# A change to a kernel

A Trainium2 kernel in raw Bass. Each change is traced through the code before it is run; then its result is given, and at the end why.

## The inputs

From the reference program:

~~~python
kernel_name = 'mk_sandwich_d2_jaxref_r8_f7cb27'
~~~

The reference program's inputs, by name, type and shape:

~~~text
L0_attn_x: float32 [16, 512, 128]
L0_attn_ln_g: float32 [128]
L0_attn_ln_b: float32 [128]
L0_attn_W_hidden: float32 [128, 512]
L0_attn_b_hidden: float32 [512]
L0_attn_W_qk: float32 [128, 128]
L0_attn_b_qk: float32 [128]
L0_attn_os_gamma: float32 [2, 128]
L0_attn_os_beta: float32 [2, 128]
L0_attn_W_out: float32 [256, 128]
L0_attn_b_out: float32 [128]
L0_ffn_W_r: float32 [128, 128]
L0_ffn_W_k: float32 [128, 128]
L0_ffn_W_v: float32 [128, 128]
L0_ffn_mu_r: float32 [128]
L0_ffn_mu_k: float32 [128]
L1_attn_Wq: float32 [128, 128]
L1_attn_Wk: float32 [128, 128]
L1_attn_Wv: float32 [128, 128]
L1_attn_Wo: float32 [128, 128]
L1_ffn_gamma_x: float32 [128]
L1_ffn_gamma_slot: float32 [128]
L1_ffn_slot_embeds: float32 [8, 64, 128]
L1_ffn_w1: float32 [128, 512]
L1_ffn_w2: float32 [512, 128]
~~~

## The kernel

This version passes the check below. Parts that the changes do not touch are left out, as marked.

~~~python
from contextlib import ExitStack
import numpy as np
import concourse.bass as bass
from concourse import mybir
from concourse.alu_op_type import AluOpType as ALU
F32 = mybir.dt.float32
BF16 = mybir.dt.bfloat16
ACT = mybir.ActivationFunctionType
AXX = mybir.AxisListType.X
P = 128
B = 16
N = 512
T = N // P
D = 128
HID = 256
NH, DH = 16, 8
HH = NH // 2
E_T = 512
# ... lines 19 to 26 left out
def live(b):
    return not isinstance(b, int) or 0 <= b < B
def upto(engine, sem, value):
    if not isinstance(value, int) or value > 0:
        engine.wait_ge(sem, value)
def run_steps(engine, step, first, loop_from, loop_to, last):
    for s in range(first, loop_from):
        step(s, s % 2)
    with engine.Fori(0, (loop_to - loop_from) // 2) as pair:
        for k in range(2):
            step(2 * pair + (loop_from + k), (loop_from + k) % 2)
    for s in range(loop_to, last):
        step(s, s % 2)
# ... lines 40 to 61 left out
        self.ps = ctx.enter_context(nc.psum_tensor("ps", [P, 8, N], F32))
        self.ident = self.sb("ident", [P, P])
        self.ident_bf = self.sb("ident_bf", [P, P], BF16)
        self.eps = self.sb("eps", [P, T])
        self.minus_half = self.sb("minus_half", [P, T])
        self.minus_one = self.sb("minus_one", [P, T])
    def sb(self, name, shape, dtype=F32):
        return self.ctx.enter_context(self.nc.sbuf_tensor(name, shape, dtype))
    def sem(self, name):
        return self.ctx.enter_context(self.nc.semaphore(name))
# ... lines 72 to 74 left out
    def sb(self, name, shape, dtype=F32):
        return self.ctx.enter_context(self.nc.sbuf_tensor(f"{self.prefix}_{name}", shape, dtype))
    def sem(self, name):
        handle = self.nc.alloc_semaphore(name=f"{self.prefix}_{name}")
        self.sems.append(handle)
        return handle
# ... lines 81 to 83 left out
class Stats:
    def __init__(self, layer, name, with_shift=False):
# ... lines 86 to 95 left out
        self.rstd_done = layer.sem(f"{name}_rstd_done")
# ... lines 97 to 99 left out
def take_moments(core, dve, st, src, b):
    nc = core.nc
    for t in range(T):
        nc.vector.bn_stats(st.stats[:, t, :], src(t)).then_inc(st.stats_done, 1)
    dve.wait_ge(st.stats_done, T * b + T)
    dve.sem_inc(core.tick, 1)
    for t in range(T):
        last = nc.vector.bn_aggr(st.moments[:, t, :], st.stats[:, t, :])
    last.then_inc(st.moments_done, 1)
def take_rstd(core, pool, st, b):
    nc = core.nc
    pool.wait_ge(st.moments_done, b + 1)
    nc.gpsimd.tensor_tensor(st.shifted[:, :], st.moments[:, :, 1], core.eps[:, :],
                            ALU.add).then_inc(st.shifted_done, 1)
    pool.wait_ge(st.shifted_done, 2 * b + 1 if st.with_shift else b + 1)
    nc.gpsimd.tensor_tensor(st.rstd[:, :], st.shifted[:, :], core.minus_half[:, :],
                            ALU.pow).then_inc(st.rstd_done, 1)
def take_shift(core, pool, st, b):
    nc = core.nc
    nc.gpsimd.tensor_tensor(st.minus_mean[:, :], st.moments[:, :, 0], core.minus_one[:, :],
                            ALU.mult).then_inc(st.shifted_done, 1)
    pool.wait_ge(st.shifted_done, 2 * b + 2)
    pool.wait_ge(st.rstd_done, b + 1)
    nc.gpsimd.tensor_tensor(st.shift[:, :], st.minus_mean[:, :], st.rstd[:, :],
                            ALU.mult).then_inc(st.shift_done, 1)
def normalize_act(nc, st, dst, src):
    for t in range(T):
        last = nc.scalar.activation(dst(t), src(t), ACT.Identity, bias=st.shift[:, t:t + 1],
                                    scale=st.rstd[:, t:t + 1])
    return last
def normalize(nc, st, dst, src):
    for t in range(T):
        last = nc.vector.tensor_scalar(dst(t), src(t), st.moments[:, t, 0:1], st.rstd[:, t:t + 1],
                                       ALU.subtract, ALU.mult)
    return last
# ... lines 135 to 137 left out
        L = Layer(core, "setup", ctx)
# ... lines 139 to 150 left out
def gated_attention(core):
    nc, dram, x, ps = core.nc, core.dram, core.x, core.ps
    with ExitStack() as ctx:
        L = Layer(core, "gau", ctx)
# ... lines 155 to 176 left out
        ln_x, ln_a, ln_y = Stats(L, "ln_x"), Stats(L, "ln_a"), Stats(L, "ln_y")
        weights_in = L.sem("weights_in")
        x_in = [L.sem("x_in_even"), L.sem("x_in_odd")]
        a_ok, n2_ok, a_bias_ok = L.sem("a_ok"), L.sem("n2_ok"), L.sem("a_bias_ok")
# ... lines 181 to 186 left out
        out_mm, y_ok, z_ok, x_ok = L.sem("out_mm"), L.sem("y_ok"), L.sem("z_ok"), L.sem("x_ok")
        BK_NT, BK_VALUE, BK_GATE, BK_SCORE = 0, 1, 3, 5
        BK_QK, BK_ATTN, BK_OUT = 0, 5, 7
# ... lines 190 to 201 left out
        with nc.Block() as block:
# ... lines 203 to 215 left out
            def _(dve):
                dve.wait_ge(weights_in, W_IN)
                def step(s, u):
                    g, f, gu, fu = s + 2, s + 1, u, 1 - u
# ... lines 220 to 233 left out
                    if live(g):
                        dve.wait_ge(ln_x.rstd_done, g + 1)
                        upto(dve, a_bias_ok, g - 1)
                        normalize(nc, ln_x, lambda t: a[:, gu, t, :], lambda t: x[:, g, t, :]).then_inc(a_ok, 1)
# ... lines 238 to 246 left out
                    if live(g):
                        dve.wait_ge(a_ok, g + 1)
                        take_moments(core, dve, ln_a, lambda t: a[:, gu, t, :], g)
                    if live(s):
                        dve.wait_ge(gate_ok, s + 1)
                        upto(dve, out_mm, s)
                        for j in range(2):
                            dve.wait_ge(attn_mm, 2 * s + j + 1)
                            nc.vector.tensor_tensor(gatedT[:, j, :], ps[:, BK_ATTN + j, :], gateT[:, u, j, :],
                                                    ALU.mult).then_inc(gated_ok, 1)
                    if live(g):
                        dve.wait_ge(ln_a.rstd_done, g + 1)
                        upto(dve, nT_mm, g)
                        normalize(nc, ln_a, lambda t: n2[:, t, :], lambda t: a[:, gu, t, :]).then_inc(n2_ok, 1)
                    if live(s):
                        dve.wait_ge(out_mm, s + 1)
                        dve.wait_ge(a_bias_ok, s + 1)
                        upto(dve, z_ok, s)
                        nc.vector.tensor_tensor(y[:, :, :], ps[:, BK_OUT, :].rearrange("p (t d) -> p t d", t=T),
                                                a_bias[:, u, :, :], ALU.add).then_inc(y_ok, 1)
                        dve.wait_ge(y_ok, s + 1)
                        take_moments(core, dve, ln_y, lambda t: y[:, t, :], s)
                        dve.wait_ge(ln_y.rstd_done, s + 1)
                        upto(dve, x_ok, s)
                        normalize(nc, ln_y, lambda t: z[:, t, :], lambda t: y[:, t, :]).then_inc(z_ok, 1)
                run_steps(dve, step, -2, 1, 13, B)
            @block.gpsimd
            def _(pool):
                pool.wait_ge(weights_in, W_IN)
                def step(s, u):
                    g, f, gu, fu = s + 2, s + 1, u, 1 - u
                    if live(f):
                        pool.wait_ge(a_ok, f + 1)
                        upto(pool, y_ok, f - 1)
                        nc.gpsimd.tensor_tensor(
                            a_bias[:, fu, :, :], a[:, fu, :, :], b_out[:, :].unsqueeze(1).broadcast_to([P, T, D]),
                            ALU.add).then_inc(a_bias_ok, 1)
# ... lines 284 to 286 left out
                    if live(f):
                        pool.wait_ge(qk_act_ok, f + 1)
                        upto(pool, score_mm, 3 * f)
                        nc.gpsimd.tensor_tensor(q_aff[:, :], qk_act[:, :], os_gamma[:, 0:1].broadcast_to([P, N]),
                                                ALU.mult).then_inc(q_aff_ok, 1)
                        pool.wait_ge(q_aff_ok, 2 * f + 1)
                        nc.gpsimd.tensor_tensor(q_aff[:, :], q_aff[:, :], os_beta[:, 0:1].broadcast_to([P, N]),
                                                ALU.add).then_inc(q_aff_ok, 1)
                        pool.wait_ge(q_aff_ok, 2 * f + 2)
                        nc.gpsimd.tensor_tensor(qT[:, :], q_aff[:, :], inv_pos[:, :], ALU.mult)
                        nc.gpsimd.tensor_scalar(kT[:, :], qk_act[:, :], os_gamma[:, 1:2], os_beta[:, 1:2],
                                                ALU.mult, ALU.add).then_inc(qk_ok, 1)
                    if live(s):
                        take_rstd(core, pool, ln_y, s)
                        pool.wait_ge(z_ok, s + 1)
                        pool.sem_inc(core.tick, 1)
                        nc.gpsimd.tensor_tensor(x[:, s, :, :], x[:, s, :, :], z[:, :, :], ALU.add).then_inc(x_ok, 1)
                run_steps(pool, step, -2, 1, 13, B)
            @block.scalar
            def _(act):
                act.wait_ge(weights_in, W_IN)
                def step(s, u):
                    f, fu = s + 1, 1 - u
                    if live(f):
                        act.wait_ge(nT_mm, f + 1)
                        nc.scalar.activation(nT[:, :], ps[:, BK_NT, :], ACT.Identity, bias=ln_b,
                                             scale=ln_g).then_inc(nT_ok, 1)
                    if live(s):
                        upto(act, attn_mm, 2 * s)
                        for bank, w in ((0, N), (1, N), (2, width(2))):
                            act.wait_ge(relu_ok, 3 * s + bank + 1)
                            nc.scalar.activation(prob[:, bank, 0:w], relu[:, bank, 0:w],
                                                 ACT.Square).then_inc(prob_ok, 1)
                    if live(f):
                        act.wait_ge(value_pre_ok, f + 1)
                        upto(act, attn_mm, 2 * (f - 1))
                        nc.scalar.activation(value[:, fu, :, :], value_pre[:, :, :], ACT.Silu).then_inc(value_ok, 1)
                        upto(act, gated_ok, 2 * (f - 1))
                        act.wait_ge(gate_mm, f + 1)
                        for j in range(2):
                            last = nc.scalar.activation(gateT[:, fu, j, :], ps[:, BK_GATE + j, :], ACT.Silu,
                                                        bias=b_gate[:, j:j + 1])
                        last.then_inc(gate_ok, 1)
                        act.wait_ge(qk_mm, f + 1)
                        upto(act, qk_ok, f)
                        nc.scalar.activation(qk_act[:, :], ps[:, BK_QK, :], ACT.Silu,
                                             bias=b_qk).then_inc(qk_act_ok, 1)
                run_steps(act, step, -2, 1, 13, B)
            @block.tensor
            def _(pe):
                pe.wait_ge(weights_in, W_IN)
                def step(s, u):
                    f, fu = s + 1, 1 - u
# ... lines 340 to 377 left out
                    if live(s):
# ... lines 379 to 384 left out
                        last.then_inc(out_mm, 1)
                run_steps(pe, step, -2, 1, 13, B)
        L.free_semaphores()
def channel_mix(core):
    nc, dram, x, ps = core.nc, core.dram, core.x, core.ps
    with ExitStack() as ctx:
        L = Layer(core, "mix", ctx)
# ... lines 392 to 401 left out
        ln_x, ln_y = Stats(L, "ln_x", with_shift=True), Stats(L, "ln_y", with_shift=True)
        weights_in, zero_ok = L.sem("weights_in"), L.sem("zero_ok")
        a_ok, aT_mm, aT_ok = L.sem("a_ok"), L.sem("aT_mm"), L.sem("aT_ok")
# ... lines 405 to 407 left out
        out_mm, y_ok, z_ok, x_ok = L.sem("out_mm"), L.sem("y_ok"), L.sem("z_ok"), L.sem("x_ok")
# ... lines 409 to 412 left out
        with nc.Block() as block:
# ... lines 414 to 418 left out
            def _(dve):
                nc.vector.memset(aT[:, 0:1], 0.0).then_inc(zero_ok, 1)
                def step(s, u):
                    m, g = s + 4, s + 2
                    if live(g):
                        dve.wait_ge(aT_ok, g + 1)
                        upto(dve, mixed_ok, 2 * g)
                        nc.vector.tensor_tensor(step_aT[:, :], aT[:, 1:1 + N], aT[:, 0:N],
                                                ALU.subtract).then_inc(step_ok, 1)
                        dve.wait_ge(step_ok, g + 1)
                        upto(dve, k_mm, g)
                        nc.vector.scalar_tensor_tensor(mixed_k[:, :], step_aT[:, :], mu_k, aT[:, 0:N],
                                                       ALU.mult, ALU.add).then_inc(mixed_ok, 1)
                        upto(dve, r_mm, g)
                        nc.vector.scalar_tensor_tensor(mixed_r[:, :], step_aT[:, :], mu_r, aT[:, 0:N],
                                                       ALU.mult, ALU.add).then_inc(mixed_ok, 1)
                    if live(m):
                        upto(dve, ln_x.shift_done, m)
                        take_moments(core, dve, ln_x, lambda t: x[:, m, t, :], m)
                    if live(s):
                        dve.wait_ge(out_mm, s + 1)
                        dve.wait_ge(r_ok, s + 1)
                        upto(dve, z_ok, s - 1)
                        nc.vector.tensor_tensor(y[:, u, :, :], ps[:, BK_OUT, :].rearrange("p (t d) -> p t d", t=T),
                                                r[:, u, :, :], ALU.mult).then_inc(y_ok, 1)
                        dve.wait_ge(y_ok, s + 1)
                        upto(dve, ln_y.shift_done, s)
                        take_moments(core, dve, ln_y, lambda t: y[:, u, t, :], s)
# ... lines 447 to 452 left out
            def _(pool):
                def step(s, u):
                    h, p, done = s + 3, s - 1, s - 2
                    if live(h):
                        upto(pool, a_ok, h)
                        take_rstd(core, pool, ln_x, h)
                        take_shift(core, pool, ln_x, h)
                    if live(p):
                        upto(pool, z_ok, p)
                        take_rstd(core, pool, ln_y, p)
                        take_shift(core, pool, ln_y, p)
                    if live(done):
                        pool.wait_ge(z_ok, done + 1)
                        pool.sem_inc(core.tick, 1)
                        nc.gpsimd.tensor_tensor(x[:, done, :, :], x[:, done, :, :], z[:, :, :],
                                                ALU.add).then_inc(x_ok, 1)
                run_steps(pool, step, -3, 3, 11, B + 2)
            @block.scalar
            def _(act):
                def step(s, u):
                    h, g, f, done = s + 3, s + 2, s + 1, s - 2
                    if live(done):
                        act.wait_ge(ln_y.shift_done, done + 1)
                        upto(act, x_ok, done)
                        normalize_act(nc, ln_y, lambda t: z[:, t, :],
                                      lambda t: y[:, u, t, :]).then_inc(z_ok, 1)
                    if live(g):
                        act.wait_ge(aT_mm, g + 1)
                        upto(act, mixed_ok, 2 * g)
                        nc.scalar.copy(aT[:, 1:1 + N], ps[:, BK_AT, :]).then_inc(aT_ok, 1)
# ... lines 483 to 486 left out
                    if live(h):
                        act.wait_ge(ln_x.shift_done, h + 1)
                        upto(act, aT_mm, h)
                        normalize_act(nc, ln_x, lambda t: a[:, t, :], lambda t: x[:, h, t, :]).then_inc(a_ok, 1)
# ... lines 491 to 500 left out
            def _(pe):
                def step(s, u):
                    h, f = s + 3, s + 1
                    if live(f):
                        pe.wait_ge(mixed_ok, 2 * f + 1)
                        upto(pe, relu_ok, f)
                        nc.tensor.matmul(ps[:, BK_K, :], w_k[:, :], mixed_k[:, :], start=True,
                                         stop=True).then_inc(k_mm, 1)
                        pe.wait_ge(mixed_ok, 2 * f + 2)
                        upto(pe, r_ok, f)
                        for t in range(T):
                            last = nc.tensor.matmul(ps[:, BK_R, t * D:t * D + D], mixed_r[:, t * P:t * P + P],
                                                    w_r[:, :], start=True, stop=True)
                        last.then_inc(r_mm, 1)
                    if live(s):
                        pe.wait_ge(k_act_ok, s + 1)
                        upto(pe, y_ok, s)
                        for t in range(T):
                            last = nc.tensor.matmul(ps[:, BK_OUT, t * D:t * D + D], k_act[:, t * P:t * P + P],
                                                    w_v[:, :], start=True, stop=True)
                        last.then_inc(out_mm, 1)
                    if live(h):
                        pe.wait_ge(a_ok, h + 1)
                        upto(pe, aT_ok, h)
                        for t in range(T):
                            last = nc.tensor.transpose(ps[:, BK_AT, t * P:t * P + P], a[:, t, :], core.ident[:, :])
                        last.then_inc(aT_mm, 1)
# ... lines 528 to 553 left out
def causal_attention(core):
    nc, dram, x, ps = core.nc, core.dram, core.x, core.ps
    with ExitStack() as ctx:
        L = Layer(core, "att", ctx)
# ... lines 558 to 569 left out
        top = L.sb("top", [P, T, NH])
        top_parts = L.sb("top_parts", [P, 2, T, 2, HH], BF16)
        top_row = L.sb("top_row", [2 * HH, N], BF16)
# ... lines 573 to 577 left out
        ln_x, ln_y = Stats(L, "ln_x"), Stats(L, "ln_y")
        weights_in, made, ones_in = L.sem("weights_in"), L.sem("made"), L.sem("ones_in")
        v_made = L.sem("v_made")
        a_ok, aT_mm, aT_ok = L.sem("a_ok"), L.sem("aT_mm"), L.sem("aT_ok")
# ... lines 582 to 586 left out
        top_mm, top_ok, hi_ok, parts_ok = L.sem("top_mm"), L.sem("top_ok"), L.sem("hi_ok"), L.sem("parts_ok")
        row_mm, row_ok, row_in = L.sem("row_mm"), L.sem("row_ok"), L.sem("row_in")
# ... lines 589 to 591 left out
        o_T_mm, o_T_ok, out_mm, y_ok, z_ok, x_ok = (L.sem("o_T_mm"), L.sem("o_T_ok"), L.sem("out_mm"), L.sem("y_ok"),
                                                    L.sem("z_ok"), L.sem("x_ok"))
        BK_SCORE, BK_TOP, BK_ATTN, BK_SHARED = 0, 2, 6, 7
# ... lines 595 to 604 left out
        with nc.Block() as block:
            @block.sync
            def _(sp):
                def load_top_row(b, half, u):
                    sp.wait_ge(row_ok, 2 * b + half + 1)
                    sp.dma_start(q_stack[KS:KM, u, half * HH:half * HH + HH, :],
                                 top_row[:, :]).then_inc(row_in, 16)
# ... lines 612 to 619 left out
                def step(s, u):
                    g, m = s + 2, s + 1
                    if live(s):
                        load_top_row(s, 1, u)
                        sp.wait_ge(score_mm, SLOTS * (2 * s + 1))
                    if live(g):
                        load_stacks(g, 0, u)
                    if live(m):
                        load_top_row(m, 0, 1 - u)
                    if live(g):
                        if live(s):
                            sp.wait_ge(score_mm, SLOTS * (2 * s + 2))
                        load_stacks(g, 1, u)
# ... lines 633 to 639 left out
            def _(dve):
                def reduce_unit(m, n):
# ... lines 642 to 652 left out
                    r.then_inc(top_ok, 1)
                def split_top(m, half):
                    k = 2 * m + half
                    dve.wait_ge(top_ok, SLOTS * m + SLOTS // 2 * (half + 1))
                    upto(dve, row_mm, k - 1)
                    src = top[:, :, half * HH:half * HH + HH]
                    nc.vector.tensor_scalar(top_parts[:, half, :, 0, :], src, -1.0, None, ALU.mult).then_inc(hi_ok, 1)
# ... lines 660 to 663 left out
                def rotate(g, i):
# ... lines 665 to 667 left out
                    nc.vector.tensor_tensor(out[:, :], shared, table[:, :], ALU.mult).then_inc(rope_ok, 1)
                def normal_group(b, group):
# ... lines 670 to 672 left out
                    nc.vector.reciprocal(o_rsum[:, :, :], heads[:, :, :, DH]).then_inc(rsum_ok, 1)
# ... lines 674 to 676 left out
                    nc.vector.tensor_tensor(o[:, :, group * GH:group * GH + GH, :], heads[:, :, :, 0:DH],
                                            o_rsum[:, :, :].unsqueeze(3).broadcast_to([P, T, GH, DH]),
                                            ALU.mult).then_inc(o_ok, 1)
                def step(s, u):
                    l, g, m, p = s + 3, s + 2, s + 1, s - 1
                    for n in range(SLOTS):
# ... lines 683 to 692 left out
                        if live(p) and n == 10:
                            dve.wait_ge(y_ok, p + 1)
# ... lines 695 to 697 left out
                        if live(p) and n == 14:
                            dve.wait_ge(ln_y.rstd_done, p + 1)
                            upto(dve, x_ok, p)
                            normalize(nc, ln_y, lambda t: z[:, t, :], lambda t: y[:, t, :]).then_inc(z_ok, 1)
                        if live(l) and n == 12:
                            take_moments(core, dve, ln_x, lambda t: x[:, l, t, :], l)
                        if live(l) and n == 16:
                            dve.wait_ge(ln_x.rstd_done, l + 1)
                            upto(dve, aT_mm, l)
                            normalize(nc, ln_x, lambda t: a[:, t, :], lambda t: x[:, l, t, :]).then_inc(a_ok, 1)
# ... lines 708 to 716 left out
            def _(pool):
                def add_rotated(g, w):
# ... lines 719 to 721 left out
                    nc.gpsimd.tensor_tensor(full[:, :], by_cos[:, :], by_sin[:, :], ALU.add).then_inc(full_ok, 1)
# ... lines 723 to 748 left out
                def step(s, u):
                    l, g, p = s + 3, s + 2, s - 1
                    for n in range(SLOTS):
                        if live(s):
                            keep_causal(s, n)
                        if live(g):
                            for w, slot in ((0, 5), (1, 10)):
                                if n == slot:
                                    add_rotated(g, w)
                                if n == slot + 1:
                                    take_rest(g, w, 0)
                                if n == slot + 3:
                                    take_rest(g, w, 1)
                        if live(p) and n == 12:
                            take_rstd(core, pool, ln_y, p)
                        if live(p) and n == 16:
                            pool.wait_ge(z_ok, p + 1)
                            pool.sem_inc(core.tick, 1)
                            nc.gpsimd.tensor_tensor(x[:, p, :, :], x[:, p, :, :], z[:, :, :],
                                                    ALU.add).then_inc(x_ok, 1)
                        if live(l) and n == 14:
                            take_rstd(core, pool, ln_x, l)
# ... lines 771 to 775 left out
            def _(act):
# ... lines 777 to 792 left out
                def take_group(s, group):
# ... lines 794 to 796 left out
                    nc.scalar.copy(oT[:, :], ps[:, BK_ATTN, :]).then_inc(oT_ok, 1)
                def take_top_rows(b, half):
                    k = 2 * b + half
                    act.wait_ge(row_mm, k + 1)
                    upto(act, row_in, 16 * k)
                    nc.scalar.copy(top_row[:, :], shared_bf[0:2 * HH, 0:N]).then_inc(row_ok, 1)
                def step(s, u):
                    g, m, p = s + 2, s + 1, s - 1
                    for n in range(SLOTS):
                        if live(s):
                            exp_unit(s, n)
                        if live(g) and n == 0:
                            act.wait_ge(aT_mm, g + 1)
                            upto(act, v_mm, g - 1)
                            nc.scalar.copy(aT[:, u, :], shared).then_inc(aT_ok, 1)
# ... lines 812 to 818 left out
                        if live(p) and n == 5:
                            act.wait_ge(o_T_mm, p + 1)
                            upto(act, out_mm, p)
                            nc.scalar.copy(o_T[:, :], shared).then_inc(o_T_ok, 1)
# ... lines 823 to 825 left out
                        if live(p) and n == 7:
                            act.wait_ge(out_mm, p + 1)
                            upto(act, z_ok, p)
                            nc.scalar.copy(y[:, :, :], shared_td).then_inc(y_ok, 1)
                        if live(m) and n == 11:
                            act.wait_ge(v_mm, m + 1)
                            upto(act, attn_mm, 3 * GROUPS * (m - 1))
                            nc.scalar.copy(v[:, 1 - u, :, :, 0:DH], shared.rearrange(
# ... lines 834 to 836 left out
                run_steps(act, step, FIRST_STEP, 3, 13, B + 1)
            @block.tensor
            def _(pe):
# ... lines 840 to 853 left out
                def top_unit(m, n, i, u):
                    if n % (SLOTS // 2) == 0 and i == 0:
                        pe.wait_ge(stack_in[n // (SLOTS // 2)], STACK_IN * (m + 1))
                    if i == 0:
                        upto(pe, top_ok, SLOTS * m + n - 1)
                    bank = ps[:, BK_TOP + n % 2 * 2 + i, :]
                    parts, (mask_at, masks) = top_unit_parts(n, i)
                    for j, (qt, head, c) in enumerate(parts):
                        nc.tensor.matmul(bank[:, c:c + (qt + 1) * P], q_stack[0:KS, u, head, qt * P:qt * P + P],
                                         k_stack[0:KS, u, head, 0:(qt + 1) * P], start=j == 0, stop=False,
                                         skip_group_check=True)
                    if masks == 1:
                        out = bank[:, mask_at:mask_at + P]
                    else:
                        stride = P if mask_at == 2 * P else 2 * P
                        out = bank.rearrange("p (i c) -> p i c", c=P)[:, mask_at // P::stride // P, :]
                    last = nc.tensor.matmul(out, core.ident_bf[:, :], future_bf[:, 0:masks, :], start=False,
                                            stop=True, skip_group_check=True)
                    if i == 1:
                        last.then_inc(top_mm, 1)
# ... lines 874 to 891 left out
                def use_shared(s, task):
# ... lines 893 to 898 left out
                    elif name in ("top_early", "top_late"):
                        pe.wait_ge(row_ok, 2 * b + 1 + (name == "top_late"))
# ... lines 901 to 907 left out
                    elif name == "out":
                        pe.wait_ge(y_ok, b + 1)
# ... lines 910 to 917 left out
                def top_rows(b, half):
# ... lines 919 to 922 left out
                    last.then_inc(row_mm, 1)
                def step(s, u):
                    g, m, p = s + 2, s + 1, s - 1
                    for n in range(SLOTS):
                        for i in range(2):
                            if live(s):
                                score_unit(s, n, i, u)
                            if live(m):
                                top_unit(m, n, i, 1 - u)
# ... lines 932 to 942 left out
                        for slot, task, ahead in SHARED:
# ... lines 944 to 946 left out
                            if task == "aT":
                                pe.wait_ge(a_ok, g + 1)
# ... lines 949 to 976 left out
                            elif task == "out":
# ... lines 978 to 981 left out
                                last.then_inc(out_mm, 1)
# ... lines 983 to 989 left out
                run_steps(pe, step, 0, 3, 13, B + 1)
def soft_mixture(core):
    nc, dram, x, ps = core.nc, core.dram, core.x, core.ps
    with ExitStack() as ctx:
        L = Layer(core, "moe", ctx)
# ... lines 995 to 998 left out
        slotT, slotT_bf = L.sb("slotT", [P, E_T]), L.sb("slotT_bf", [P, E_T], BF16)
# ... lines 1000 to 1004 left out
        top = L.sb("top", [P, 2, 2 * T])
        top_parts = L.sb("top_parts", [P, T, 2], BF16)
        top_row = L.sb("top_row", [2, 2, T, P], BF16)
        shifted = L.sb("shifted", [P, 2, E_T])
        weight = L.sb("weight", [P, 2 * T, N])
        slot_rsum, slot_in = L.sb("slot_rsum", [P, T]), L.sb("slot_in", [P, T, D])
        slot_inT, hiddenT = L.sb("slot_inT", [P, E_T]), L.sb("hiddenT", [P, FF // P, E_T])
        slot_out = L.sb("slot_out", [P, T, D + 1])
        y_rsum, y, z = L.sb("y_rsum", [P, T]), L.sb("y", [P, T, D]), L.sb("z", [P, T, D])
        ln_x, rms, ln_y = Stats(L, "ln_x"), Stats(L, "rms"), Stats(L, "ln_y")
        weights_in, made = L.sem("weights_in"), L.sem("made")
        a_ok, mean_sq_ok, rrms_ok, unit_ok = L.sem("a_ok"), L.sem("mean_sq_ok"), L.sem("rrms_ok"), L.sem("unit_ok")
        token_ok, tokenT_mm, tokenT_ok, tokenT_bf_ok = (L.sem("token_ok"), L.sem("tokenT_mm"), L.sem("tokenT_ok"),
                                                        L.sem("tokenT_bf_ok"))
        top_mm, top_ok, hi_ok, parts_ok = L.sem("top_mm"), L.sem("top_ok"), L.sem("hi_ok"), L.sem("parts_ok")
        row_mm, row_ok = L.sem("row_mm"), L.sem("row_ok")
        logit_mm, shifted_ok, rank_mm, weight_ok = (L.sem("logit_mm"), L.sem("shifted_ok"), L.sem("rank_mm"),
                                                    L.sem("weight_ok"))
        turned_mm, combine_ok = L.sem("turned_mm"), L.sem("combine_ok")
        slot_mm, slot_rsum_ok, slot_ok = L.sem("slot_mm"), L.sem("slot_rsum_ok"), L.sem("slot_ok")
        slotT_mm, slotT_ok = L.sem("slotT_mm"), L.sem("slotT_ok")
        hidden_mm, hidden_ok = L.sem("hidden_mm"), L.sem("hidden_ok")
# ... lines 1027 to 1033 stand in the diff
            return ps[:, BK_WIDE + t // 2, t % 2 * (D + 1):t % 2 * (D + 1) + D + 1]
        def wide_sums(bank):
            return ps[:, BK_WIDE + bank, 0:2 * (D + 1)].rearrange("p (t c) -> p t c", t=2)[:, :, D]
        w_loads = [(w1[:, :], dram["w1"]), (w2[:, :, :], dram["w2"].rearrange("(j p) d -> p j d", p=P)),
                   (gamma_row[:, :], dram["gamma_x"].partition_broadcast(P)),
                   (gamma_slot_row[:, :], dram["gamma_slot"].partition_broadcast(P)),
                   (gamma[:, :], dram["gamma_x"].rearrange("(p o) -> p o", o=1)),
                   (slot_raw[:, :, :], dram["slot_embeds"].rearrange("(h e) s d -> (e s) h d", h=T))]
        W_IN = 16 * len(w_loads)
        def take_rrms(pool, k):
            pool.wait_ge(rms.moments_done, k + 1)
            nc.gpsimd.tensor_tensor(mean_sq[:, :], rms.moments[:, :, 0], rms.moments[:, :, 0],
                                    ALU.mult).then_inc(mean_sq_ok, 1)
            pool.wait_ge(mean_sq_ok, 3 * k + 1)
            nc.gpsimd.tensor_tensor(mean_sq_sum[:, :], mean_sq[:, :], rms.moments[:, :, 1],
                                    ALU.add).then_inc(mean_sq_ok, 1)
# ... lines 1050 to 1056 left out
        with nc.Block() as block:
# ... lines 1058 to 1062 left out
            def _(dve):
                nc.vector.memset(ones[:, :], 1.0)
                nc.vector.memset(token[:, :, :, D:D + 1], 1.0)
                nc.vector.memset(slot_out[:, :, D:D + 1], 1.0)
                dve.wait_ge(weights_in, W_IN)
                take_moments(core, dve, rms, lambda t: slot_raw[:, t, :], 0)
                dve.wait_ge(rrms_ok, 1)
                for t in range(T):
                    last = nc.vector.scalar_tensor_tensor(slot_n[:, t, :], slot_raw[:, t, :], rrms[:, t:t + 1],
                                                          gamma_slot_row[:, :], ALU.mult, ALU.mult)
# ... lines 1073 to 1081 left out
            def _(pe):
                pe.wait_ge(made, 1)
                for t in range(T):
                    last = nc.tensor.transpose(ps[:, 0, t * P:t * P + P], slot_n[:, t, :], core.ident[:, :])
                last.then_inc(made, 1)
        with nc.Block() as block:
            @block.vector
# ... lines 1089 to 1099 stand in the diff
                            if i == 0:
                                dve.wait_ge(top_ok, 8 * s + 8)
                            upto(dve, turned_mm, 4 * s + i - 1)
                            nc.vector.tensor_scalar(shifted[:, i % 2, :], ps[:, BK_LOGIT + i % 2, :],
                                                    top[:, u, T + i:T + i + 1], None,
                                                    ALU.subtract).then_inc(shifted_ok, 1)
# ... lines 1106 to 1113 stand in the diff
                        upto(dve, row_mm, f)
                        nc.vector.tensor_scalar(top_parts[:, :, 0], top[:, fu, 0:T], -1.0, None,
                                                ALU.mult).then_inc(hi_ok, 1)
# ... lines 1117 to 1125 stand in the diff
                            nc.vector.reciprocal(slot_rsum[:, 2 * j:2 * j + 2], wide_sums(j)).then_inc(slot_rsum_ok, 1)
                            dve.wait_ge(slot_rsum_ok, 2 * s + j + 1)
                            for t in (2 * j, 2 * j + 1):
                                last = nc.vector.tensor_scalar(slot_in[:, t, :], wide(t)[:, 0:D],
                                                               slot_rsum[:, t:t + 1], None, ALU.mult)
# ... lines 1131 to 1143 stand in the diff
                        upto(dve, tokenT_mm, g)
# ... lines 1145 to 1190 stand in the diff
                    sp.wait_ge(x_ok, b + 1)
                    sp.dma_start(dram["out"][b].rearrange("(t p) d -> p t d", p=P),
                                 x[:, b, :, :]).then_inc(stored, 16)
# ... lines 1194 to 1199 stand in the diff
                        act.wait_ge(tokenT_mm, f + 1)
                        upto(act, logit_mm, 4 * (f - 1))
                        nc.scalar.activation(tokenT[:, 1 - u, :], ps[:, BK_T, :], ACT.Copy,
                                             scale=gamma[:, 0:1]).then_inc(tokenT_ok, 1)
                    if live(s):
                        for i in range(T):
                            act.wait_ge(rank_mm, 4 * s + i + 1)
                            if i == 0:
                                upto(act, slot_mm, 2 * s)
                            nc.scalar.activation(weight[:, i, :], ps[:, BK_LOGIT + i % 2, :],
                                                 ACT.Exp).then_inc(weight_ok, 1)
                            act.wait_ge(turned_mm, 4 * s + i + 1)
                            if i == 0:
                                upto(act, out_mm, 2 * s)
# ... lines 1214 to 1219 stand in the diff
                            nc.scalar.copy(slot_inT[:, 2 * j * P:2 * (j + 1) * P],
                                           ps[:, BK_T + j, 0:2 * P]).then_inc(slotT_ok, 1)
                        upto(act, slot_out_mm, 2 * s)
                        for j in range(FF // P):
# ... lines 1224 to 1242 stand in the diff
                        pe.wait_ge(weight_ok, 4 * s + i - 1)
                    nc.tensor.matmul(ps[:, BK_LOGIT + i % 2, :], tokenT[:, u, i * P:i * P + P], slotT[:, :],
                                     start=True, stop=False, skip_group_check=True).then_inc(logit_mm, 1)
                def finish_logits(s, u, i):
                    pe.wait_ge(shifted_ok, 4 * s + i + 1)
                    nc.tensor.matmul(ps[:, BK_LOGIT + i % 2, :], ones[:, :], top_row[:, u, :, :], start=False,
                                     stop=True, skip_group_check=True).then_inc(rank_mm, 1)
# ... lines 1250 to 1254 left out
                def step(s, u):
                    f = s + 1
                    if live(f):
                        pe.wait_ge(unit_ok, f + 1)
                        upto(pe, slot_out_ok, 2 * (f - 1))
                        for t in range(T):
                            last = nc.tensor.transpose(ps[:, BK_T, t * P:t * P + P], unit[:, t, :], core.ident[:, :])
                        last.then_inc(tokenT_mm, 1)
                    if live(s):
                        upto(pe, hidden_ok, 4 * s)
                        logits(s, u, 0)
                        pe.wait_ge(row_ok, s + 1)
                        for i in range(1, T):
                            logits(s, u, i)
# ... lines 1269 to 1278 stand in the diff
                        for i in range(T):
# ... lines 1280 to 1286 stand in the diff
                        last.then_inc(row_mm, 1)
                    if live(s):
                        pe.wait_ge(weight_ok, 4 * s + 4)
                        pe.wait_ge(token_ok, s + 1)
                        upto(pe, y_ok, 2 * s)
                        for e in range(T):
                            for t in range(T):
                                last = nc.tensor.matmul(wide(e), weight[:, t, e * P:e * P + P], token[:, u, t, :],
# ... lines 1295 to 1297 left out
                    if live(f):
                        top_unit(f, 4)
                    if live(s):
                        for e in range(T):
                            if e == 2 and live(f):
                                top_unit(f, 5)
# ... lines 1304 to 1307 left out
                            last = nc.tensor.transpose(ps[:, BK_T + e // 2, e % 2 * P:e % 2 * P + P], slot_in[:, e, :],
# ... lines 1309 to 1311 left out
                    elif live(f):
                        top_unit(f, 5)
                    if live(f):
                        top_unit(f, 6)
                    if live(s):
                        pe.wait_ge(slotT_ok, 2 * s + 2)
                        for j in range(FF // P):
# ... lines 1319 to 1322 left out
                            if j == 1 and live(f):
                                top_unit(f, 7)
                    elif live(f):
                        top_unit(f, 7)
                    if live(s):
                        for e in range(T):
                            for j in range(FF // P):
                                if e == 0:
                                    pe.wait_ge(hidden_ok, 4 * s + j + 1)
                                last = nc.tensor.matmul(ps[:, BK_T + e // 2, e % 2 * D:e % 2 * D + D],
                                                        hiddenT[:, j, e * P:e * P + P], w2[:, j, :], start=j == 0, stop=j == FF // P - 1)
                            if e % 2:
                                last.then_inc(slot_out_mm, 1)
                        for t in range(T):
                            for e in range(T):
                                if t == 0 and e % 2 == 0:
                                    pe.wait_ge(slot_out_ok, 2 * s + e // 2 + 1)
                                last = nc.tensor.matmul(wide(t), weight[:, T + e, t * P:t * P + P],
                                                        slot_out[:, e, :], start=e == 0, stop=e == T - 1)
                            if t % 2:
                                last.then_inc(out_mm, 1)
                run_steps(pe, step, -2, 1, 13, B)
def build(nc, dram):
    with ExitStack() as ctx:
        core = Core(nc, ctx, dram)
        core.tick = core.sem("tick")
# ... lines 1349 to 1353 left out
def kernel(**inputs):
# ... lines 1355 to 1378 left out
    dram["out"] = nc.dram_tensor("out", (B, N, D), F32, kind="ExternalOutput").ap()
# ... lines 1380 to 1382 left out
~~~

## The check

Each version is built for the chip and then run in the instruction-level simulator with its race detector on. The run must end, and the outputs must be finite and agree with the reference within bounds. A version can fail by a data race, a semaphore race, a deadlock, NaN or inf, wrong values, a read of memory that it has not written, or a refusal by the build. The simulator fills memory that was never written with NaN and refuses most reads of bytes that still belong to an earlier tile.

## Change 1, to the kernel above

~~~diff
--- before.py
+++ after.py
@@ -1027,7 +1027,8 @@
         slot_out_mm, slot_out_ok = L.sem("slot_out_mm"), L.sem("slot_out_ok")
         out_mm, y_rsum_ok, y_ok, z_ok, x_ok = (L.sem("out_mm"), L.sem("y_rsum_ok"), L.sem("y_ok"), L.sem("z_ok"),
                                                L.sem("x_ok"))
-        stored = L.sem("stored")
+        stored, table_ok = L.sem("stored"), L.sem("table_ok")
+        warm = L.sb("warm", [P, 1])
         BK_T, BK_TURNED, BK_TOP, BK_ROW, BK_LOGIT, BK_WIDE = 0, 1, 2, 3, 4, 6
         row_ps = ps[:, BK_ROW, :].bitcast(BF16)
         def wide(t):
@@ -1089,11 +1090,18 @@
             def _(dve):
                 def top_unit(f, fu, i):
                     dve.wait_ge(top_mm, 8 * f + i + 1)
-                    nc.vector.reduce_max(top[:, fu, i:i + 1], ps[:, BK_TOP, :], AXX).then_inc(top_ok, 1)
-                def step(s, u):
-                    g, f, fu = s + 2, s + 1, 1 - u
-                    if live(g):
-                        take_moments(core, dve, ln_x, lambda t: x[:, g, t, :], g)
+                    nc.vector.reduce_max(top[:, fu, i:i + 1], ps[:, BK_TOP + i % 2, :], AXX).then_inc(top_ok, 1)
+                def step(s, u):
+                    g, f, fu, p = s + 2, s + 1, 1 - u, s - 1
+                    if live(p):
+                        for j in range(2):
+                            dve.wait_ge(out_mm, 2 * p + j + 1)
+                            nc.vector.reciprocal(y_rsum[:, 2 * j:2 * j + 2], wide_sums(j)).then_inc(y_rsum_ok, 1)
+                            dve.wait_ge(y_rsum_ok, 2 * p + j + 1)
+                            for t in (2 * j, 2 * j + 1):
+                                last = nc.vector.tensor_scalar(y[:, t, :], wide(t)[:, 0:D], y_rsum[:, t:t + 1],
+                                                               None, ALU.mult)
+                            last.then_inc(y_ok, 1)
                     for i in range(T):
                         if live(s):
                             dve.wait_ge(logit_mm, 4 * s + i + 1)
@@ -1106,8 +1114,11 @@
                         if live(f) and i == 0:
                             dve.wait_ge(tokenT_ok, f + 1)
                             nc.vector.tensor_copy(tokenT_bf[:, :], tokenT[:, fu, :]).then_inc(tokenT_bf_ok, 1)
-                        if live(f) and i:
-                            top_unit(f, fu, i - 1)
+                        if live(f) and i == 1:
+                            top_unit(f, fu, 0)
+                        if live(f) and i == 2:
+                            top_unit(f, fu, 1)
+                            top_unit(f, fu, 2)
                     if live(f):
                         top_unit(f, fu, 3)
                         dve.wait_ge(top_ok, 8 * f + 4)
@@ -1117,9 +1128,9 @@
                         dve.wait_ge(hi_ok, f + 1)
                         nc.vector.scalar_tensor_tensor(top_parts[:, :, 1], top[:, fu, 0:T], -1.0, top_parts[:, :, 0],
                                                        ALU.mult, ALU.subtract).then_inc(parts_ok, 1)
-                    if live(g):
-                        dve.wait_ge(ln_x.rstd_done, g + 1)
-                        normalize(nc, ln_x, lambda t: a[:, t, :], lambda t: x[:, g, t, :]).then_inc(a_ok, 1)
+                    if live(p):
+                        dve.wait_ge(y_ok, 2 * p + 2)
+                        take_moments(core, dve, ln_y, lambda t: y[:, t, :], p)
                     if live(s):
                         for j in range(2):
                             dve.wait_ge(slot_mm, 2 * s + j + 1)
@@ -1131,13 +1142,28 @@
                             last.then_inc(slot_ok, 1)
                     if live(f):
                         top_unit(f, fu, 4)
+                    if live(g):
+                        dve.wait_ge(ln_x.rstd_done, g + 1)
+                        normalize(nc, ln_x, lambda t: a[:, t, :], lambda t: x[:, g, t, :]).then_inc(a_ok, 1)
+                    if live(f):
                         top_unit(f, fu, 5)
+                        top_unit(f, fu, 6)
                     if live(g):
                         dve.wait_ge(a_ok, g + 1)
                         take_moments(core, dve, rms, lambda t: a[:, t, :], g + 1)
                     if live(f):
-                        top_unit(f, fu, 6)
                         top_unit(f, fu, 7)
+                    if live(p):
+                        dve.wait_ge(ln_y.rstd_done, p + 1)
+                        upto(dve, x_ok, p)
+                        normalize(nc, ln_y, lambda t: z[:, t, :], lambda t: y[:, t, :]).then_inc(z_ok, 1)
+                    if live(s):
+                        upto(dve, out_mm, 2 * s)
+                        for j in range(2):
+                            dve.wait_ge(slot_out_mm, 2 * s + j + 1)
+                            nc.vector.tensor_copy(slot_out[:, 2 * j:2 * j + 2, 0:D],
+                                                  ps[:, BK_T + j, 0:2 * D].rearrange(
+                                                      "p (t d) -> p t d", t=2)).then_inc(slot_out_ok, 1)
                     if live(g):
                         dve.wait_ge(rrms_ok, g + 2)
                         upto(dve, token_ok, g)
@@ -1145,46 +1171,31 @@
                         for t in range(T):
                             last = nc.vector.tensor_scalar(unit[:, t, :], a[:, t, :], rrms[:, t:t + 1], None, ALU.mult)
                         last.then_inc(unit_ok, 1)
-                    if live(s):
-                        upto(dve, out_mm, 2 * s)
-                        for j in range(2):
-                            dve.wait_ge(slot_out_mm, 2 * s + j + 1)
-                            nc.vector.tensor_copy(slot_out[:, 2 * j:2 * j + 2, 0:D],
-                                                  ps[:, BK_T + j, 0:2 * D].rearrange(
-                                                      "p (t d) -> p t d", t=2)).then_inc(slot_out_ok, 1)
-                        for j in range(2):
-                            dve.wait_ge(out_mm, 2 * s + j + 1)
-                            nc.vector.reciprocal(y_rsum[:, 2 * j:2 * j + 2], wide_sums(j)).then_inc(y_rsum_ok, 1)
-                            dve.wait_ge(y_rsum_ok, 2 * s + j + 1)
-                            for t in (2 * j, 2 * j + 1):
-                                last = nc.vector.tensor_scalar(y[:, t, :], wide(t)[:, 0:D], y_rsum[:, t:t + 1],
-                                                               None, ALU.mult)
-                            last.then_inc(y_ok, 1)
-                        dve.wait_ge(y_ok, 2 * s + 2)
-                        take_moments(core, dve, ln_y, lambda t: y[:, t, :], s)
-                        dve.wait_ge(ln_y.rstd_done, s + 1)
-                        upto(dve, x_ok, s)
-                        normalize(nc, ln_y, lambda t: z[:, t, :], lambda t: y[:, t, :]).then_inc(z_ok, 1)
-                run_steps(dve, step, -2, 1, 13, B)
+                    h = s + 3
+                    if live(h):
+                        take_moments(core, dve, ln_x, lambda t: x[:, h, t, :], h)
+                run_steps(dve, step, -3, 3, 11, B + 1)
             @block.gpsimd
             def _(pool):
                 def step(s, u):
-                    g, f = s + 2, s + 1
+                    h, g, f, p = s + 3, s + 2, s + 1, s - 1
                     if live(f):
                         pool.wait_ge(unit_ok, f + 1)
                         upto(pool, slot_mm, 2 * (f - 1))
                         nc.gpsimd.tensor_tensor(token[:, 1 - u, :, 0:D], unit[:, :, :],
                                                 gamma_row[:, :].unsqueeze(1).broadcast_to([P, T, D]),
                                                 ALU.mult).then_inc(token_ok, 1)
+                    if live(p):
+                        take_rstd(core, pool, ln_y, p)
                     if live(g):
-                        take_rstd(core, pool, ln_x, g)
                         take_rrms(pool, g + 1)
-                    if live(s):
-                        take_rstd(core, pool, ln_y, s)
-                        pool.wait_ge(z_ok, s + 1)
+                    if live(p):
+                        pool.wait_ge(z_ok, p + 1)
                         pool.sem_inc(core.tick, 1)
-                        nc.gpsimd.tensor_tensor(x[:, s, :, :], x[:, s, :, :], z[:, :, :], ALU.add).then_inc(x_ok, 1)
-                run_steps(pool, step, -2, 1, 13, B)
+                        nc.gpsimd.tensor_tensor(x[:, p, :, :], x[:, p, :, :], z[:, :, :], ALU.add).then_inc(x_ok, 1)
+                    if live(h):
+                        take_rstd(core, pool, ln_x, h)
+                run_steps(pool, step, -3, 3, 11, B + 1)
             @block.sync
             def _(sp):
                 with sp.Fori(0, B) as b:
@@ -1194,6 +1205,9 @@
                 sp.wait_ge(stored, 16 * B)
             @block.scalar
             def _(act):
+                def load_table(function, k):
+                    upto(act, table_ok, k - 1)
+                    nc.scalar.activation(warm[:, :], core.eps[:, 0:1], function).then_inc(table_ok, 1)
                 def step(s, u):
                     f = s + 1
                     if live(f):
@@ -1214,6 +1228,13 @@
                             nc.scalar.activation(weight[:, T:2 * T, i * P:i * P + P],
                                                  ps[:, BK_TURNED, :].rearrange("p (e c) -> p e c", e=T),
                                                  ACT.Exp).then_inc(combine_ok, 1)
+                    if live(f):
+                        act.wait_ge(row_mm, f + 1)
+                        upto(act, rank_mm, 4 * (f - 1))
+                        nc.scalar.copy(top_row[:, 1 - u, :, :], row_ps[0:2, 0:E_T].rearrange(
+                            "r (i p) -> r i p", i=T)).then_inc(row_ok, 1)
+                    if live(s):
+                        load_table(ACT.Gelu, 2 * s + 1)
                         upto(act, hidden_mm, 4 * s)
                         for j in range(2):
                             act.wait_ge(slotT_mm, 2 * s + j + 1)
@@ -1224,19 +1245,17 @@
                             act.wait_ge(hidden_mm, 4 * s + j + 1)
                             nc.scalar.activation(hiddenT[:, j, :], ps[:, BK_LOGIT + j % 2, :],
                                                  ACT.Gelu).then_inc(hidden_ok, 1)
-                    if live(f):
-                        act.wait_ge(row_mm, f + 1)
-                        upto(act, rank_mm, 4 * (f - 1))
-                        nc.scalar.copy(top_row[:, 1 - u, :, :], row_ps[0:2, 0:E_T].rearrange(
-                            "r (i p) -> r i p", i=T)).then_inc(row_ok, 1)
+                        load_table(ACT.Exp, 2 * s + 2)
                 run_steps(act, step, -2, 1, 13, B)
             @block.tensor
             def _(pe):
                 def top_unit(f, i):
-                    upto(pe, top_ok, 8 * f + i)
+                    upto(pe, top_ok, 8 * f + i - 1)
+                    if i == 5:
+                        pe.wait_ge(row_ok, f + 1)
                     lhs, rhs = (slotT_bf, tokenT_bf) if i < T else (tokenT_bf, slotT_bf)
                     c = i % T * P
-                    nc.tensor.matmul(ps[:, BK_TOP, :], lhs[:, c:c + P], rhs[:, :], start=True,
+                    nc.tensor.matmul(ps[:, BK_TOP + i % 2, :], lhs[:, c:c + P], rhs[:, :], start=True,
                                      stop=True).then_inc(top_mm, 1)
                 def logits(s, u, i):
                     if i >= 2:
@@ -1269,10 +1288,8 @@
                             finish_logits(s, u, i - 1)
                             if i == 1 and live(f):
                                 pe.wait_ge(tokenT_bf_ok, f + 1)
-                            if live(f):
-                                top_unit(f, i - 1)
-                        if live(f):
-                            top_unit(f, 3)
+                            for k in ((0, 1), (2,), (3,))[i - 1] if live(f) else ():
+                                top_unit(f, k)
                         finish_logits(s, u, 3)
                     elif live(f):
                         pe.wait_ge(tokenT_bf_ok, f + 1)
@@ -1280,7 +1297,6 @@
                             top_unit(f, i)
                     if live(f):
                         pe.wait_ge(parts_ok, f + 1)
-                        upto(pe, row_ok, f)
                         for i in range(T):
                             last = nc.tensor.transpose(row_ps[0:2, i * P:i * P + P], top_parts[:, i, :],
                                                        core.ident_bf[:, :])
~~~

### Trace

1. Hunks in order.
- 1027: adds semaphore `table_ok` and SBUF `warm [P,1]`.
- 1089: DVE reads `BK_TOP + i % 2` (banks 2, 3). The output part for p = s-1 opens the step, touching banks 6, 7, `y_rsum`, `y`, `y_ok`; `ln_x` moments leave the top.
- 1106: DVE takes top units 0 | 1,2 | 3.
- 1117: `ln_y` moments of p replace the `a` normalize.
- 1131: `a` normalize goes after unit 4, unit 6 before the rms moments, then z of p, then the `slot_out` copy.
- 1145: `unit` follows; `ln_x` moments of h = s+3 close the step; range -3..16. Pool is reordered to match.
- 1194, 1214, 1224: ACT gains `load_table`, and the row copy moves ahead of Gelu.
- 1230s (PE): `upto(pe, top_ok, 8 * f + i - 1)`, plus a `row_ok` wait at i == 5.
- 1269, 1280: PE issues units (0,1),(2),(3), and `upto(pe, row_ok, f)` goes.

2. New names. `warm` is written by ACT only and never read; 4 bytes per partition is small growth. `upto(act, table_ok, k - 1)` gives 0, 1, 2, 3 for s = 0, 1, so each overwrite follows the last completion; in the middle at s = 7 it gives 14 and 15, at s = 15 it gives 30 and 31. Only ACT increments it. The input `core.eps[:, 0:1]` is SBUF fp32 that Pool already reads in `take_rstd` without a wait in this layer. Exp and Gelu without a bias argument are already used here.

3. Does two-bank top reuse overwrite an unread result? Unit i follows unit i-2 in its bank. The wait for unit i is 8f+i-1, which counts units 0..i-2 of f. Unit 2 waits 8f+1 (unit 0 read); unit 7 waits 8f+6 (units 0..5 read). Across batches, unit 0 of f waits 8f-1, so unit 6 of f-1 is read; unit 1 waits 8f. For f = 0 the values -1 and 0 are skipped, and nothing is pending. Closed by the arithmetic.

4. Bank 3 is also `BK_ROW`. PSUM collisions are by bank and quadrant, reads against reads included, as the Trainium skill's PSUM page states. Row transposes wait `parts_ok >= f+1`; DVE issues that after `wait_ge(top_ok, 8 * f + 4)`, so units 1 and 3 are read. ACT then reads rows 0:2 and increments `row_ok`. Unit 5 is the next bank 3 writer, and `if i == 5: pe.wait_ge(row_ok, f + 1)` holds it. DVE's read of unit 5 needs `top_mm`, hence comes later still. Unit 4 uses bank 2. The removed `row_ok >= f` before the next row transposes is implied by unit 5 of f-1, which waited exactly that value. No overlap remains.

5. Can unit 5 deadlock? It is inside `e == 2` of the slot transposes. ACT's row copy needs `row_mm f+1` and `rank_mm >= 4(f-1) = 4s`; it now stands before the `slotT_mm` waits and Gelu. At the old position it would have stood behind `hidden_mm`, which PE issues after unit 5; the move removes that cycle. The ACT work before it is the weight/combine loop, whose rank and turned results PE makes before the row transposes. At s = -1, f = 0, the `elif` path calls unit 5 and ACT still copies the row.

6. Logit loop by hand, s = 0, f = 1. PE: logits 0, 1, finish 0 (`shifted_ok` 1), `tokenT_bf_ok` 2, units 0, 1 (waits 7, 8, met). DVE i=0: shifted 0, copy of `tokenT_bf`. DVE i=1: shifted 1, unit 0. PE i=2: logits 2, finish 1, unit 2 waits 9, met by DVE's unit 0. DVE i=2: needs logits 2, then shifted 2, units 1 and 2. PE i=3: logits 3, finish 2, unit 3 waits 10, met by unit 1. DVE i=3: shifted 3, unit 3; PE then finish 3. Progress is complete. The turned transposes are in left-out lines. `tokenT_bf` reuse follows `top_ok >= 8s+8 = 8f`.

7. Is the delayed output safe? PE step s-1 increments `out_mm` to 2p+2. DVE at the head of step s reads banks 6 and 7 and raises `y_ok` to 2p+2 = 2s. PE's slot matmul in step s waits `upto(pe, y_ok, 2 * s)` before writing `wide(e)`. DVE reaches those reads without needing step-s PE work, so no cycle. At s = 16, p = 15: `out_mm` 32 exists, and f, g, s, h are dead. DVE and Pool both run to 16.

8. `y` is overwritten after normalize of p-1 read it, both on DVE. Pool's `z_ok >= p` led to x and `ln_x` work: Pool's `take_rstd(ln_x, h)` follows `z_ok`, and DVE waits `ln_x.rstd_done` only later in the step. That chain is therefore too late for this write. The write still sits behind the `slot_out`, `unit` and moments operations, with `stats_done` waited inside `take_moments`, an increment from a later instruction of the same FIFO. `y_rsum` RAW is guarded by `y_ok`'s neighbour `wait_ge(y_rsum_ok, 2 * p + j + 1)`.

9. Statistics. `ln_x`: moments h are written at the end of s, after normalize g; `a_ok >= g+1` was waited before the rms moments, and `rstd_done >= g+1` shows Pool read the old moments. Pool's new rstd waits `moments_done >= h+1`, after those reads. `ln_y`: Pool rewrites rstd for p after waiting `z_ok >= p` a step earlier. `rrms`: Pool's `take_rrms(g+1)` follows `unit_ok >= f+1 = g`. z: `upto(dve, x_ok, p)` protects the earlier add.

10. DVE/Pool cycle? Pool step s order: token f (`unit_ok`, DVE end of s-1), ln_y rstd, rrms, x add, ln_x rstd. DVE order: ln_y moments, normalize a (Pool end of s-1), rms moments, z, slot_out, unit, ln_x moments. Each Pool wait is met earlier than DVE's dependent wait. First trips: s = -3 does `ln_x` 0; s = -2 normalizes 0, waits `rrms_ok` 2, writes unit 0, takes moments 1. Unit g waits `token_ok` g, and `tokenT_mm` g from PE's head of step s: present.

11. `slot_out` copy now precedes unit. It waits `slot_out_mm`, which needs slots, `slotT`, Gelu and unit 7; DVE has reduced unit 7 before it. PE's next unit transpose into bank 0 waits `unit_ok` and `slot_out_ok >= 2s`. At s = 15, with no f, bank 1 is safe since PE's step 14 waited `slot_out_ok` 30.

12. Parities and ranges. Loop from 3 to 11: four pairs, u = (3+k)%2, h up to 13, p from 2; all live. Tail is 11..16 and the prologue -3..2. `x[:, h, t, :]` at s = 12 reaches 15; s = 13 is dead. The conditional tuple iteration gives units 0 to 3 exactly once.

13. Weighing: no fault was followed to a failure. The riskiest new access is odd top units writing bank 3, shared with the row transposes; `pe.wait_ge(row_ok, f + 1)` and the `parts_ok` wait close it. Left-out turned-transpose lines are the remaining uncertainty. The forecast is a pass.

Verdict before the run: it passes the check (chance of passing: 88 in 100).

### Result

The version passed the check.

## Why change 1 passed

A near version deadlocked:

~~~text
DeadlockException: Deadlock detected!
simulate(): machine quiescent with 23 timeline(s) still parked — deadlock:
  core 0 I-10100: parked on SemWait { wait: SyncWait { sync_type: semaphore, id: 196, ant_name: Some("moe_top_mm"), wait_mode: sem_ge_imm, wait_value: Some(14), wait_reg: None }, receive_overhead_ns: 7 }
  core 0 I-11289: parked on SemWait { wait: SyncWait { sync_type: semaphore, id: 179, ant_name: Some("moe_rms_moments_done"), wait_mode: sem_ge_imm, wait_value: Some(4), wait_reg: None }, receive_overhead_ns: 35 }
[cut]
~~~

From that version to this one:

~~~diff
--- before.py
+++ after.py
@@ -1229,4 +1229,10 @@
                                                  ps[:, BK_TURNED, :].rearrange("p (e c) -> p e c", e=T),
                                                  ACT.Exp).then_inc(combine_ok, 1)
+                    if live(f):
+                        act.wait_ge(row_mm, f + 1)
+                        upto(act, rank_mm, 4 * (f - 1))
+                        nc.scalar.copy(top_row[:, 1 - u, :, :], row_ps[0:2, 0:E_T].rearrange(
+                            "r (i p) -> r i p", i=T)).then_inc(row_ok, 1)
+                    if live(s):
                         load_table(ACT.Gelu, 2 * s + 1)
                         upto(act, hidden_mm, 4 * s)
@@ -1241,9 +1247,4 @@
                                                  ACT.Gelu).then_inc(hidden_ok, 1)
                         load_table(ACT.Exp, 2 * s + 2)
-                    if live(f):
-                        act.wait_ge(row_mm, f + 1)
-                        upto(act, rank_mm, 4 * (f - 1))
-                        nc.scalar.copy(top_row[:, 1 - u, :, :], row_ps[0:2, 0:E_T].rearrange(
-                            "r (i p) -> r i p", i=T)).then_inc(row_ok, 1)
                 run_steps(act, step, -2, 1, 13, B)
             @block.tensor
~~~

The easiest place to break is PSUM bank 3, which odd top units now share with `BK_ROW`. Unit 5 may write it only after ACT has read the rows, hence `if i == 5: pe.wait_ge(row_ok, f + 1)`. That wait is safe from deadlock because ACT's `top_row` copy now stands before `load_table(ACT.Gelu, 2 * s + 1)` and the `slotT_mm` and `hidden_mm` waits. The copy needs only `row_mm` and `rank_mm >= 4 * (f - 1)`, both produced before unit 5.

The near version put the copy after the Gelu loop. The first batch escapes: at s = -1 ACT has no live(s) work. At s = 0, f = 1, PE waits at unit 5 for `row_ok` 2. ACT cannot reach the copy, since the `hidden_mm` it needs is issued after unit 5; likely it stops even earlier, at `slotT_mm`.

The message fits. `moe_top_mm` value 14 is 8f + i + 1 with f = 1, i = 5: DVE waiting for that unit. `moe_rms_moments_done` value 4 is Pool's `take_rrms` with k = 3, so g = 2 and s = 0, behind the stalled DVE. The PE and ACT waits are cut from the print.

The deciding rule comes from the code: an engine's program order must not place an increment behind a wait that depends on it. The kernel before change 1 also copied after Gelu, but no top unit waited for `row_ok` there.

On a chip. No chip run of this version is shown, and a pass in the simulator leaves that open.

The trace in hindsight. The forecast was right. Step 5 decided it, with step 4 for the bank; the near run confirms its cycle.

Step 8 is false in the tail: "behind the slot_out, unit and moments operations, with `stats_done` waited" fails from s = 14, because step 13 has h = 16, which is dead; from step 14 g is dead too. What closes every write of `y` is `out_mm` for p: PE first waits `slot_out_ok`, which DVE increments after the earlier `ln_y` normalize.

Step 5's claim that turned results precede the row transposes rested on left-out lines, as did step 6's progress. The pass settles those doubts for the simulator.

To carry over. When two uses share a PSUM bank and a new wait guards the handover, trace the engine that gives the increment: every wait ahead of it in that engine's program order must be met by work issued before the new wait, checked on the first step where both batches are live.
